# A change to a kernel

A Trainium2 kernel in raw Bass. Each change is traced through the code before it is run; then its result is given, and at the end why.

## The inputs

The reference program's inputs, by name, type and shape:

~~~text
x: float32 [4, 512, 128]
ctx_1024: float32 [4, 154, 128]
mask_Bx1xSxS2_ik1: int32 [4, 1, 512, 154]
L0_attn_Wk: float32 [128, 128]
L0_attn_Wq: float32 [128, 128]
L0_attn_Wv: float32 [128, 128]
L0_xattn_wq: float32 [128, 128]
L0_xattn_bq: float32 [128]
L0_xattn_wk: float32 [128, 128]
L0_xattn_bk: float32 [128]
L0_xattn_wv: float32 [128, 128]
L0_xattn_bv: float32 [128]
L0_xattn_wo: float32 [128, 128]
L0_xattn_bo: float32 [128]
L0_ffn_Wq: float32 [128, 128]
L0_ffn_bq: float32 [128]
L0_ffn_Wk: float32 [128, 128]
L0_ffn_bk: float32 [128]
L0_ffn_Wv: float32 [128, 128]
L0_ffn_bv: float32 [128]
L0_ffn_Wo: float32 [128, 128]
L0_ffn_bo: float32 [128]
L0_ffn_Wg: float32 [128, 8]
L0_ffn_bg: float32 [8]
L0_ffn_W1: float32 [8, 128, 512]
L0_ffn_b1: float32 [8, 512]
L0_ffn_W2: float32 [8, 512, 128]
L0_ffn_b2: float32 [8, 128]
L0_ffn_g1: float32 [128]
L0_ffn_be1: float32 [128]
L0_ffn_g2: float32 [128]
L0_ffn_be2: float32 [128]
~~~

## The kernel

This version passes the check below. Parts that the changes do not touch are left out, as marked.

~~~python
from contextlib import ExitStack
import numpy as np
import concourse.bass as bass
from concourse import mybir
F32 = mybir.dt.float32
F32R = mybir.dt.float32r
BF16 = mybir.dt.bfloat16
I32 = mybir.dt.int32
ALU = mybir.AluOpType
ACT = mybir.ActivationFunctionType
AX = mybir.AxisListType
P = 128
B = 4
S = 512
T = S // P
D = 128
# ... lines 17 to 19 left out
G = H // HG
# ... lines 21 to 23 left out
NE = 8
FF = 512
FC = FF // P
NJ = NE * FC
# ... lines 28 to 32 left out
ROW_XBQ, ROW_XBK, ROW_FBQ, ROW_FBK, ROW_G1, ROW_BE1 = range(NJ, NJ + 6)
NROWS = NJ + 6
COL_FBQR, COL_FBKR = NROWS, NROWS + 1
VEC_XBV, VEC_XBO, VEC_FBV, VEC_FBO, VEC_G2, VEC_BE2 = range(6)
def shape_constants():
# ... lines 38 to 64 left out
    misc[:, 8:8 + T * NE] = np.tile(NE - np.arange(NE), T)[None, :]
    return dict(eye=eye, tri=tri, sel=sel, rep=rep, rot=rot, cos=cos, sin=sin, misc=misc)
class Own:
# ... lines 68 to 70 left out
        self.n += 1
        return ins.then_inc(self.sem, 1)
    def wait(self):
# ... lines 74 to 96 stand in the diff
        if name == label:
            return range(n, n + count)
        n += count
    assert label == "all" and n == NJ, (label, n)
    return range(NJ)
def gap_downs(label):
    js = gap_chunks(label)
    flush = label in MOE_FLUSH or label == "all"
    prior = js.start > 0 and not any(gap_chunks(f).stop == js.start for f in MOE_FLUSH)
    first = js.start - 1 if prior else js.start
    return range(first, js.stop if flush else max(js.stop - 1, first))
# ... lines 108 to 122 stand in the diff
        def sb(name, shape, dt=F32):
            return stack.enter_context(nc.sbuf_tensor(name, shape, dt))
        def sem(name):
# ... lines 126 to 137 left out
        rank = misc[:, 8:8 + T * NE].rearrange("p (t e) -> p t e", t=T)
# ... lines 139 to 143 left out
        wg = sb("wg", [P, NE])
        w1 = sb("w1", [P, NE, FF])
        w2 = sb("w2", [P, NJ, D])
        b2 = sb("b2", [NE, D])
        cols = sb("cols", [P, NROWS + 2])
        vecs = sb("vecs", [P, 6, D])
        bg = sb("bg", [P, NE])
# ... lines 151 to 198 left out
        x2 = sb("x2", [P, T, D])
# ... lines 200 to 202 left out
        gt = sb("gt", [P, 10, T, NE])
        gs = sb("gs", [P, 9, T])
        comb = sb("comb", [P, T, NE])
        combT = sb("combT", [NE, S])
# ... lines 207 to 211 left out
        banks = stack.enter_context(nc.psum_tensor("banks", [P, 8, 512], F32))
        bank = [banks[:, i, :] for i in range(8)]
        k = {name: sem(name) for name in (
# ... lines 215 to 224 left out
            "x_s1", "x_max", "x_q2_mm", "x_q2_act", "x_q2_dve", "x_s2", "x_exp", "x_st", "x_expt", "x_av", "x_ot",
            "o_turned", "on_ready", "on_turned", "onT_ready", "o_proj", "x2b_ready", "hat3b_ready",
            "f_proj", "f_vp", "f_rope", "f_full", "f_hi", "f_lo", "f_v", "f_st_mm", "f_qst0", "f_st", "f_s1", "f_max",
            "f_q2_mm", "f_q2", "f_s2", "f_exp", "f_av", "f_ot", "f_ot3",
            "g_logits", "g_biased", "g_shift", "g_exp", "g_comb", "g_turned", "combT_ready", "comb_stored", "comb_loaded",
            "h_ready", "h_act", "y_part", "y_scaled", "rT_added", "r_turned", "end_hat", "end_scaled",
# ... lines 231 to 233 left out
        def bc(v):
            return vecs[:, v, :].unsqueeze(1).to_broadcast([P, T, D])
        def blk(hh):
            return slice(BLK * hh, BLK * (hh + 1))
        A_BANKS = (1, 1, 2, 0)
        XQ_BANKS = (1, 2, 4, 5)
        XQ2_BANKS = (2, 3, 0, 1)
        X_SUM_BANKS = (3, 3, 3, 0)
        X_HEAD_BANKS = (4, 1, 2, 3)
        def a_scores(t):
            first = P if t == 1 else 0
            return bank[A_BANKS[t]][:, first:first + (t + 1) * P]
        def diagonal(hh):
# ... lines 247 to 250 left out
        def _(sp):
# ... lines 252 to 255 left out
            loads = [
# ... lines 257 to 264 left out
                (rows[ROW_B1:NJ, :], w["L0_ffn_b1"].rearrange("e (c p) -> (e c) p", p=P)),
# ... lines 266 to 273 left out
            expert_loads = [
                (w1[:], w["L0_ffn_W1"].rearrange("e d f -> d e f")),
                (w2[:], w["L0_ffn_W2"].rearrange("e (c p) d -> p (e c) d", p=P)),
            ]
            assert len(loads) == N_LOADS
# ... lines 279 to 285 left out
            def load_batch(b):
                if b < B:
                    sp.wait_ge(k["a_done"], b)
                    load_x(b)
                    sp.wait_ge(k["c_turned"], b)
                    load_ctx(b)
                    sp.wait_ge(k["mb_ready"], b)
                    load_mask(b)
            def load_comb(p, e):
                if NE * p + e:
                    sp.wait_ge(k["y_scaled"], NE * p + e)
                sp.dma_start(combB[:], comb_dram[p, e].partition_broadcast(P)).then_inc(k["comb_loaded"], 16)
# ... lines 298 to 301 left out
                sp.dma_start(dst, src).then_inc(k["loaded"], 16)
            load_ctx(0)
            load_mask(0)
# ... lines 305 to 318 stand in the diff
        @block.gpsimd
        def _(pool):
            for tile in (kbd, ktail, nm):
# ... lines 322 to 330 left out
            def rstd_of(n, b):
                pool.wait_ge(k[f"ln_var{n}"], b + 1)
                pool.tensor_tensor(rstd[:, n, :], ve[:, n, :], exponent, ALU.pow).then_inc(k[f"ln_rstd{n}"], 1)
            def add_experts(p, label):
                if p < 0:
                    return
                for e in gap_experts(label):
                    if p == B - 1 and e == NE - 1:
                        continue
                    pool.wait_ge(k["y_scaled"], NE * p + e + 1)
                    if e == 0:
                        if p:
                            pool.wait_ge(k["r_turned"], p)
                        pool.tensor_tensor(rT[:], x1T[:, p % 2, :], ys[:], ALU.add).then_inc(k["rT_added"], 1)
                    else:
                        pool.wait_ge(k["rT_added"], NE * p + e)
                        pool.tensor_tensor(rT[:], rT[:], ys[:], ALU.add).then_inc(k["rT_added"], 1)
            def tail(p):
                n = p + 1
                add_experts(p - 1, "ta")
                if n < B:
                    rstd_of(1, n)
                    pool.tensor_tensor(xab[:], xa[:], bc(VEC_XBO), ALU.add).then_inc(k["xab_ready"], 1)
                add_experts(p - 1, "tb")
                add_experts(p - 1, "tc")
                if p >= 0:
                    rstd_of(3, p)
                add_experts(p - 1, "td")
                add_experts(p - 1, "te")
                add_experts(p - 1, "tf")
            def gate_exp(p):
                pool.wait_ge(k["g_shift"], p + 1)
                pool.tensor_tensor(gs[:, 6, :], euler[:], gs[:, 5, :], ALU.pow).then_inc(k["g_exp"], 1)
            def end(p):
                pool.wait_ge(k["end_hat"], T * (p + 1))
# ... lines 366 to 383 stand in the diff
                pool.tensor_tensor(x2b[:, n % 2], x2[:], bc(VEC_BE2), ALU.add).then_inc(k["x2b_ready"], 1)
# ... lines 385 to 391 stand in the diff
            tail(-1)
            for n in range(B):
# ... lines 394 to 401 stand in the diff
        def _(act):
            def gelus(p, label):
                if p < 0:
                    return
                for j in gap_chunks(label):
                    act.wait_ge(k["h_ready"], NJ * p + j + 1)
                    if j >= 2:
                        act.wait_ge(k["y_part"], NJ * p + j - 1)
                    elif p:
                        act.wait_ge(k["y_part"], NJ * p)
                    act.activation(hT[:, j % 2, :], bank[h_bank(j)], ACT.Gelu,
                                   bias=cols[:, ROW_B1 + j:ROW_B1 + j + 1]).then_inc(k["h_act"], 1)
# ... lines 414 to 421 left out
            def a_probs_turned(n):
                if n:
                    act.wait_ge(k["f_av"], T * G * n)
                for t in range(T):
                    act.wait_ge(k["a_turned"], T * n + max(t, 1) + 1)
                    act.activation(pTa[:, t, 0:(t + 1) * P], a_scores(t), ACT.Copy).then_inc(k["a_probsT"], 1)
            def tail(p):
# ... lines 429 to 433 left out
                gelus(p - 1, "ta")
                gelus(p - 1, "tb")
                if after:
                    act.wait_ge(k["on_turned"], 2 * p + 2)
                    act.activation(onT[:], bank[4], ACT.Copy).then_inc(k["onT_ready"], 1)
                if ahead:
                    act.wait_ge(k["c_turned"], n + 1)
                    act.activation(ctxT[:], bank[0][:, 0:KC], ACT.Copy).then_inc(k["ctxT_ready"], 1)
                    act.wait_ge(k["m_turned"], n + 1)
                    act.activation(mT[:], bank[2].bitcast(BF16)[:, 0:S], ACT.Copy).then_inc(k["mT_ready"], 1)
                    act.activation(mTt[0:KT0, :], bank[2].bitcast(BF16)[0:KT0, S:2 * S], ACT.Copy).then_inc(k["mT_ready"], 1)
                gelus(p - 1, "tc")
# ... lines 446 to 449 left out
                gelus(p - 1, "td")
                if ahead:
# ... lines 452 to 456 left out
                    act.activation(hatT[:], bank[4], ACT.Copy).then_inc(k["ln_T1"], 1)
                gelus(p - 1, "te")
# ... lines 459 to 465 left out
                gelus(p - 1, "tf")
                if ahead:
                    for g in (0, 2):
                        act.wait_ge(k["x_qst_mm"], G * n + g + 1)
                        act.activation(qst[:, g, :], bank[XQ_BANKS[g]], ACT.Copy).then_inc(k["x_qst"], 1)
            def comb_turned(p):
# ... lines 472 to 488 stand in the diff
                    if g >= 2:
                        act.wait_ge(k["x_av"], G * n + g - 1)
                    for i in range(2):
                        act.wait_ge(k["x_s2"], 2 * G * n + 2 * g + i + 1)
                        a = PAIRS[1 - i][0]
                        act.activation(px[:, g % 2, 2 * i:2 * i + 2, :], banks[:, a:a + 2, :], ACT.Exp,
# ... lines 495 to 500 stand in the diff
                act.activation(onT[:], bank[0], ACT.Copy).then_inc(k["onT_ready"], 1)
                gelus(p, "w2")
                gelus(p, "w3")
                act.wait_ge(k["ln_turned2"], n + 1)
                act.activation(hatT[:], bank[0], ACT.Copy).then_inc(k["ln_T2"], 1)
                gelus(p, "w4")
                gelus(p, "w5a")
                act.wait_ge(k["f_full"], 2 * n + 1)
                act.activation(qhi[:], rope_f[:, 0, :], ACT.Copy).then_inc(k["f_hi"], 1)
                gelus(p, "w5b")
                act.wait_ge(k["f_full"], 2 * n + 2)
                act.activation(khi[:], rope_f[:, 1, :], ACT.Copy).then_inc(k["f_hi"], 1)
                act.wait_ge(k["f_st_mm"], 2 * G * n + 2)
                act.activation(kst[:, 0, :], bank[ST_BANKS[1]], ACT.Identity, bias=ones_row).then_inc(k["f_st"], 1)
                gelus(p, "w6")
            def self_attention(b):
                def copy_stacks(g):
                    act.wait_ge(k["f_st_mm"], 2 * (G * b + g) + 1)
                    act.activation(qst[:, g, :], bank[ST_BANKS[2 * g]], ACT.Copy).then_inc(k["f_st"], 1)
                    act.wait_ge(k["f_st_mm"], 2 * (G * b + g) + 2)
                    act.activation(kst[:, g, :], bank[ST_BANKS[2 * g + 1]], ACT.Identity, bias=ones_row).then_inc(k["f_st"], 1)
# ... lines 522 to 529 stand in the diff
                    for c in range(T):
                        for i in range(2):
                            act.wait_ge(k["f_s2"], NEXP * b + (g * T + c) * 2 + i + 1)
# ... lines 533 to 538 left out
                        if g and c == 0:
                            act.wait_ge(k["f_av"], T * G * b + g * T)
                            act.activation(ot[:, g - 1, :], bank[3], ACT.Copy).then_inc(k["f_ot"], 1)
            tail(-1)
            for n in range(B):
# ... lines 544 to 549 stand in the diff
        def _(dve):
            own = Own(dve, k["dve_own"])
            dve.wait_ge(k["front_loaded"], 16 * N_FRONT_LOADS)
# ... lines 553 to 574 left out
            def scale_experts(p, label):
                if p < 0:
                    return
                for e in gap_experts(label):
                    dve.wait_ge(k["y_part"], NJ * p + FC * (e + 1))
                    dve.wait_ge(k["comb_loaded"], 16 * (NE * p + e + 1))
                    if p or e:
                        dve.wait_ge(k["rT_added"], NE * p + e)
                    dve.tensor_tensor(ys[:], bank[Y_BANK], combB[:], ALU.mult).then_inc(k["y_scaled"], 1)
# ... lines 584 to 608 left out
            def tail(p):
# ... lines 610 to 617 left out
                scale_experts(p - 1, "ta")
# ... lines 619 to 635 left out
                scale_experts(p - 1, "tb")
                scale_experts(p - 1, "tc")
# ... lines 638 to 668 left out
                scale_experts(p - 1, "td")
                scale_experts(p - 1, "te")
# ... lines 671 to 674 left out
                scale_experts(p - 1, "tf")
# ... lines 676 to 679 left out
                if after:
                    gate_step(p, 0)
            def per_token(i):
                return gs[:, i, :].unsqueeze(2).to_broadcast([P, T, NE])
            def gate_step(p, i):
                flat = lambda j: gt[:, j]
                if i == 0:
                    dve.wait_ge(k["g_logits"], p + 1)
                    dve.tensor_tensor(flat(2), bank[3][:, 0:T * NE].rearrange("p (t e) -> p t e", e=NE),
                                      bg[:].unsqueeze(1).to_broadcast([P, T, NE]), ALU.add).then_inc(k["g_biased"], 1)
# ... lines 690 to 694 left out
                elif i == 2:
                    own.inc(dve.tensor_tensor(flat(3), flat(2), per_token(1), ALU.is_equal))
                elif i == 3:
                    own.inc(dve.tensor_tensor(flat(5), flat(3), rank, ALU.mult))
                elif i == 4:
                    own.inc(dve.reduce_max(gs[:, 2, :], flat(5), AX.X))
                elif i == 5:
                    own.inc(dve.tensor_tensor(flat(4), flat(5), per_token(2), ALU.is_equal))
                elif i == 6:
                    own.inc(dve.scalar_tensor_tensor(flat(8), flat(4), NEG, flat(2), ALU.mult, ALU.add))
                elif i == 7:
                    own.inc(dve.reduce_max(gs[:, 3, :], flat(8), AX.X))
                elif i == 8:
                    dve.tensor_tensor(gs[:, 5, :], gs[:, 3, :], gs[:, 1, :], ALU.subtract).then_inc(k["g_shift"], 1)
                    own.inc(dve.tensor_tensor(flat(6), flat(8), per_token(3), ALU.is_equal))
                elif i == 9:
                    own.inc(dve.tensor_tensor(flat(9), flat(6), rank, ALU.mult))
                elif i == 10:
                    own.inc(dve.reduce_max(gs[:, 4, :], flat(9), AX.X))
                elif i == 11:
                    own.inc(dve.tensor_tensor(flat(7), flat(9), per_token(4), ALU.is_equal))
                elif i == 12:
                    dve.wait_ge(k["g_exp"], p + 1)
                    own.inc(dve.tensor_scalar(gs[:, 0, :], gs[:, 6, :], 1.0, None, ALU.add))
                elif i == 13:
                    own.inc(dve.reciprocal(gs[:, 7, :], gs[:, 0, :]))
                elif i == 14:
                    own.inc(dve.tensor_tensor(gs[:, 8, :], gs[:, 6, :], gs[:, 7, :], ALU.mult))
                    own.inc(dve.tensor_tensor(flat(0), flat(4), per_token(7), ALU.mult))
                elif i == 15:
# ... lines 725 to 727 left out
            def end_step(p, i):
                rows_in = bank[Y_BANK].rearrange("p (t d) -> p t d", t=T)
                if i == 0:
                    dve.wait_ge(k["r_turned"], p + 1)
                    ln_stats(4, rows_in)
                elif i == 1:
                    ln_moments(4)
                else:
# ... lines 736 to 761 stand in the diff
                dve.wait_ge(k["x_kbd_act"], 2 * (n + 1))
                dve.wait_ge(k["x_kbd_dve"], 2 * (n + 1))
# ... lines 764 to 780 stand in the diff
                scale_experts(p, "w1")
                scale_experts(p, "w2")
                dve.wait_ge(k["xab_ready"], n + 1)
                dve.wait_ge(k["o_proj"], 2 * n + 1)
                own.inc(dve.tensor_tensor(x2[:].rearrange("p t d -> p (t d)"), bank[4],
                                          xab[:].rearrange("p t d -> p (t d)"), ALU.add))
                own.wait()
                ln_stats(2, x2)
                ln_moments(2)
                scale_experts(p, "w3")
                ln_rows(2, n, x2, hat3, k["ln_hat2"])
                scale_experts(p, "w4")
# ... lines 793 to 802 left out
                scale_experts(p, "w5a")
                scale_experts(p, "w5b")
                for i, hi, lo in ((0, qhi, qlo), (1, khi, klo)):
                    dve.wait_ge(k["f_hi"], 2 * n + i + 1)
                    dve.tensor_tensor(lo[:], rope_f[:, i, :], hi[:], ALU.subtract).then_inc(k["f_lo"], 1)
                dve.wait_ge(k["f_st_mm"], 2 * G * n + 1)
                dve.tensor_copy(qst[:, 0, :], bank[ST_BANKS[0]]).then_inc(k["f_qst0"], 1)
                scale_experts(p, "w6")
            def self_attention(b):
                def row_maxima(g, t):
                    for hh in range(HG):
                        dve.wait_ge(k["f_s1"], H * T * b + (g * T + t) * HG + hh + 1)
                        dve.tensor_reduce(nm[:, t, g, BLK * hh:BLK * hh + 1], bank[s1_bank(g, t, hh)],
# ... lines 816 to 821 stand in the diff
                dve.tensor_tensor(vf[:].rearrange("p t h c -> p (t h) c")[:, :, 0:DH],
                                  bank[3].rearrange("p (n d) -> p n d", d=DH),
                                  vecs[:, VEC_FBV, :].unsqueeze(1).to_broadcast([P, T, D]).rearrange("p t (h d) -> p t h d", d=DH),
# ... lines 825 to 860 left out
            tail(-1)
            for n in range(B):
# ... lines 863 to 875 stand in the diff
            end_step(B - 1, 2)
            dve.wait_ge(k["end_hat"], T * B)
# ... lines 878 to 882 left out
        def _(pe):
            pe.wait_ge(k["front_loaded"], 16 * N_FRONT_LOADS)
            def keep_warm(n, i):
                for _ in range(n):
                    pe.matmul(bank[i], eye_r[:], sel_r[:, 0].rearrange("p g q -> p (g q)"), start=True, stop=True)
# ... lines 888 to 898 stand in the diff
            def down(p, j):
                e, c = divmod(j, FC)
                if c == 0:
                    if e:
                        pe.wait_ge(k["y_scaled"], NE * p + e)
                    elif p:
                        pe.wait_ge(k["end_hat"], T * p)
                pe.wait_ge(k["h_act"], NJ * p + j + 1)
                pe.matmul(bank[Y_BANK], w2[:, FC * e + c, :], hT[:, j % 2, :], start=(c == 0),
                          stop=(c == FC - 1)).then_inc(k["y_part"], 1)
            def experts(p, label):
                if p < 0:
                    keep_warm(4 * len(gap_chunks(label)), H_BANKS[0])
                    return
                downs = gap_downs(label)
                for j in gap_chunks(label):
                    up(p, j)
                    if j - 1 in downs:
                        down(p, j - 1)
                if downs and (label in MOE_FLUSH or label == "all"):
                    down(p, downs[-1])
# ... lines 920 to 1007 left out
            def gate_logits(p):
                pe.wait_ge(k["ln_T3"], p + 1)
                for t in range(T):
                    ins = pe.matmul(bank[3][:, t * NE:(t + 1) * NE], x1T[:, p % 2, t * P:(t + 1) * P], wg[:], start=True, stop=True)
                ins.then_inc(k["g_logits"], 1)
            def turn_comb(p, i):
                pe.wait_ge(k["g_comb"], p + 1)
                for t in range(T):
                    ins = pe.transpose(bank[i][0:NE, t * P:(t + 1) * P], comb[:, t, :], eye[:])
                ins.then_inc(k["g_turned"], 1)
            def end_rows(p):
                tokens = lambda t: slice(t * P, (t + 1) * P)
                if p < B - 1:
                    pe.wait_ge(k["rT_added"], NE * (p + 1))
                    for t in range(T):
                        pe.matmul(bank[Y_BANK][:, tokens(t)], rT[:, tokens(t)], eye[:], start=(t == 0),
                                  stop=False, skip_group_check=True)
                    for t in range(T):
                        ins = pe.matmul(bank[Y_BANK][:, tokens(t)], combT[:, tokens(t)], b2[:], start=False,
                                        stop=True, skip_group_check=True)
                else:
                    pe.wait_ge(k["y_scaled"], NE * (p + 1))
                    for t in range(T):
                        pe.matmul(bank[Y_BANK][:, tokens(t)], combT[:, tokens(t)], b2[:], start=(t == 0),
                                  stop=False, skip_group_check=True)
                    for t in range(T):
                        pe.matmul(bank[Y_BANK][:, tokens(t)], ys[:, tokens(t)], eye[:], start=False,
                                  stop=False, skip_group_check=True)
                    pe.wait_ge(k["rT_added"], NE * (p + 1) - 1)
                    for t in range(T):
                        ins = pe.matmul(bank[Y_BANK][:, tokens(t)], rT[:, tokens(t)], eye[:], start=False,
                                        stop=True, skip_group_check=True)
                ins.then_inc(k["r_turned"], 1)
            def tail(p):
# ... lines 1042 to 1047 left out
                experts(p - 1, "ta")
# ... lines 1049 to 1060 left out
                experts(p - 1, "tb")
# ... lines 1062 to 1066 left out
                experts(p - 1, "tc")
# ... lines 1068 to 1071 left out
                experts(p - 1, "td")
# ... lines 1073 to 1075 left out
                experts(p - 1, "te")
# ... lines 1077 to 1081 left out
                    turn_rows(3, p, on, 3)
                experts(p - 1, "tf")
                if ahead:
# ... lines 1085 to 1107 stand in the diff
                    for h, i in enumerate((a, c)):
# ... lines 1109 to 1122 stand in the diff
                        ins = pe.matmul(bank[XQ2_BANKS[g]][:, t * P:(t + 1) * P], nm[:, t, g, :], eye_r[:], start=False,
                                        stop=(t == T - 1), skip_group_check=True)
                    ins.then_inc(k["x_q2_mm"], 1)
                def x_sums(g):
                    pe.wait_ge(k["x_exp"], 2 * (G * n + g + 1))
                    pe.wait_ge(k["x_expt"], G * n + g + 1)
                    acc = bank[X_SUM_BANKS[g]]
                    if 0 < g < G - 1:
                        pe.wait_ge(k["x_ot"], G * n + g)
                    for hh in range(HG):
                        pe.matmul(acc[blk(hh), :], vx[:, HG * g + hh, :], px[:, g % 2, hh, :], start=True,
                                  stop=False, skip_group_check=True)
                    pe.matmul(acc, vxt[:, g, :], pxt[:, g % 2, :], start=False, stop=True,
                              skip_group_check=True).then_inc(k["x_av"], 1)
                for g in range(G):
                    for i in range(2):
                        if g:
                            pe.wait_ge(k["x_exp"], 2 * (G * n + g - 1) + i + 1)
                        elif i:
                            pe.wait_ge(k["x_q2_dve"], 3 * n + 2)
                        pair = PAIRS[1 - i]
                        for q in range(2):
                            pe.matmul(bank[pair[q]], eye_b[:], mT[:], start=True, stop=False, skip_group_check=True)
                        if g == 0:
                            pe.wait_ge(k["x_q2_act"], n + 1)
                        elif g == 1:
                            pe.wait_ge(k["x_q2_dve"], 3 * n + 3)
                        for q in range(2):
                            ins = pe.matmul(bank[pair[q]], kbd[:, g, 2 * i + q, 0:P], q2st[:, g, :], start=False,
                                            stop=True, skip_group_check=True)
                        ins.then_inc(k["x_s2"], 1)
                    if g:
                        pe.wait_ge(k["x_expt"], G * n + g)
                    else:
                        pe.wait_ge(k["x_ktail"], HG * (n + 1))
                    pe.matmul(bank[2], rep_b[0:BLK, :], mTt[:], start=True, stop=False, skip_group_check=True)
                    pe.matmul(bank[2], ktail[:, g, :], q2st[:, g, :], start=False, stop=True,
# ... lines 1160 to 1165 stand in the diff
                for t in range(T):
                    turn_heads(t, X_HEAD_BANKS[t])
                experts(p, "w1")
                turn_normalised(n, 0, 0)
                experts(p, "w2")
                project_heads(n, 0, wx[:, 3, :], 4)
                experts(p, "w3")
                turn_rows(2, n, hat3, 0)
                experts(p, "w4")
                pe.wait_ge(k["ln_T2"], n + 1)
                for i in range(2):
                    pe.matmul(bank[1 + 2 * i], wf[:, i, :], hatT[:], start=True, stop=True).then_inc(k["f_proj"], 1)
                    pe.matmul(bank[2 + 2 * i], wfr[:, i, :], hatT[:], start=True, stop=True).then_inc(k["f_proj"], 1)
                experts(p, "w5a")
                experts(p, "w5b")
                pe.wait_ge(k["f_lo"], 2 * n + 2)
                for i in range(4):
                    stack_part(n, 0, i)
                experts(p, "w6")
            def stack_part(b, g, i):
                ins = pe.matmul(bank[ST_BANKS[2 * g + i // 2]], sel_r[:, i, g, :], (qhi, qlo, khi, klo)[i][:],
                                start=(i % 2 == 0), stop=(i % 2 == 1))
                if i % 2:
                    ins.then_inc(k["f_st_mm"], 1)
            def self_attention(b):
# ... lines 1191 to 1200 left out
                    pe.matmul(bank[s1_bank(g, t, hh)], qst[blk(hh), g, t * P:(t + 1) * P], kst[blk(hh), g, :],
                              start=True, stop=True).then_inc(k["f_s1"], 1)
                def q2(g):
# ... lines 1204 to 1209 stand in the diff
                                        stop=(t == T - 1), skip_group_check=True)
                    ins.then_inc(k["f_q2_mm"], 1)
                def s2(g, c, i):
# ... lines 1213 to 1215 left out
                    if i == 0 and (g < G - 1 or b == B - 1):
                        keep_warm(1, 4)
# ... lines 1218 to 1231 left out
                pe.wait_ge(k["f_st"], (2 * G - 1) * b + 1)
                pe.wait_ge(k["f_qst0"], b + 1)
                for t in range(T):
                    for i in range(2):
# ... lines 1236 to 1257 stand in the diff
                        ga, ta = divmod((g + 1) * T + c + 1, T)
                        for i in range(2):
                            if i and g * T + c == 0:
                                pe.wait_ge(k["f_st"], (2 * G - 1) * (b + 1))
# ... lines 1262 to 1267 left out
                            if ga < G:
                                s1(ga, ta, 2 * i)
                                s1(ga, ta, 2 * i + 1)
# ... lines 1271 to 1278 left out
                        if g == G - 1 and b + 1 < B:
# ... lines 1280 to 1282 left out
                            elif c == 1:
                                front_keys_queries(b + 1)
                            elif c == 2:
# ... lines 1286 to 1300 left out
            pe.wait_ge(k["setup_done"], 1)
            tail(-1)
            for n in range(B):
# ... lines 1304 to 1314 stand in the diff
    "L0_ffn_bk", "L0_ffn_Wv", "L0_ffn_bv", "L0_ffn_Wo", "L0_ffn_bo", "L0_ffn_Wg", "L0_ffn_bg", "L0_ffn_W1",
    "L0_ffn_b1", "L0_ffn_W2", "L0_ffn_b2", "L0_ffn_g1", "L0_ffn_be1", "L0_ffn_g2", "L0_ffn_be2",
]
def kernel(**inputs):
# ... lines 1319 to 1332 left out
    comb = nc.dram_tensor("gate_weights", (B, NE, S), F32, kind="Internal").ap()
# ... lines 1334 to 1337 left out
~~~

## The check

Each version is built for the chip and then run in the instruction-level simulator with its race detector on. The run must end, and the outputs must be finite and agree with the reference within bounds. A version can fail by a data race, a semaphore race, a deadlock, NaN or inf, wrong values, a read of memory that it has not written, or a refusal by the build. The simulator fills memory that was never written with NaN and refuses most reads of bytes that still belong to an earlier tile.

## Change 1, to the kernel above

~~~diff
--- before.py
+++ after.py
@@ -74,23 +74,25 @@
         if self.n:
             self.eng.wait_ge(self.sem, self.n)
 H_BANKS, Y_BANK = (6, 5), 7
-SINGLE_BANK = 4
 NEXP = 2 * G * T
 PAIRS = ((0, 1), (4, 5), (2, 3))
 UNITS = [(t, g) for t in range(T) for g in range(G)]
-COMB_POS = 12
 RING = 3
 RING_ORDER = [(0, t, hh) for t in range(T) for hh in range(HG)]
 for _g in range(G):
     _next = [(_g + 1, t, hh) for t in range(T) for hh in range(HG) if _g + 1 < G]
     RING_ORDER += _next[:2] + [(_g,)] + _next[2:]
-ST_BANKS = (3, 4, 5, 6, 7, 4, 5, 6)
+ST_BANKS = (3, 4, 5, 3, 4, 5, 6, 7)
 N_FRONT_LOADS = 6
 N_LOADS = 16 + 6 + 7
-MOE_GAPS = (("x0", 0), ("x1", 1), ("x2", 1), ("x3", 1), ("xq", 1),
-            ("w0", 1), ("w1", 1), ("w2", 2), ("w3", 4), ("w4", 2), ("w5a", 2), ("w5b", 2), ("w6", 2),
-            ("ta", 1), ("tb", 2), ("tc", 2), ("td", 3), ("te", 2), ("tf", 2))
-MOE_FLUSH = ("w6", "tf")
+MOE_GAPS = (("w0", 2), ("w1", 2), ("w2", 2), ("w3", 3), ("w4", 2), ("w5a", 2), ("w5b", 2), ("w6", 1),
+            ("o0", 1), ("o1", 1), ("o2", 1), ("o3", 1),
+            ("ta", 1), ("tb", 2), ("tc", 2), ("td", 2), ("te", 1), ("tf", 0),
+            ("x0", 1), ("x1", 1), ("x2", 1), ("x3", 1), ("xq", 0))
+MOE_FLUSH = ("o3", "xq")
+X_GAPS = ("x0", "x1", "x2", "x3", "xq")
+X_GAP_AT = {3: "x0", 7: "x1", 11: "x2", 15: "x3"}
+ONE_H_BANK = ("o0", "o1", "o2", "o3", "x0", "x1", "x2", "x3")
 def gap_chunks(label):
     n = 0
     for name, count in MOE_GAPS:
@@ -108,15 +110,18 @@
 def gap_experts(label):
     return [j // FC for j in gap_downs(label) if j % FC == FC - 1]
 def h_bank(j):
-    return H_BANKS[0] if j < SINGLE_BANK else H_BANKS[j % 2]
+    for label in ONE_H_BANK:
+        if j in gap_chunks(label):
+            return H_BANKS[0]
+    return H_BANKS[j % 2]
+def h_free(j):
+    return max([i + 1 for i in range(j) if h_bank(i) == h_bank(j)], default=0)
+EXPERTS_BEFORE_F = gap_chunks("o3").stop // FC
+assert EXPERTS_BEFORE_F * FC == gap_chunks("o3").stop
 def s1_bank(g, t, hh):
     return RING_ORDER.index((g, t, hh)) % RING
 def q2_bank(g):
     return RING_ORDER.index((g,)) % RING
-def unit_pos(u):
-    return u + (u >= COMB_POS)
-def units_done_at(pos):
-    return min(len(UNITS), pos + 1 - (pos >= COMB_POS))
 def build(nc, x, ctx_in, mask, w, consts, comb_dram, out):
     stack = ExitStack()
     with stack:
@@ -305,14 +310,15 @@
             for dst, src in expert_loads:
                 sp.dma_start(dst, src).then_inc(k["experts_loaded"], 16)
             load_batch(1)
+            load_batch(2)
             for p in range(B):
                 sp.wait_ge(k["combT_ready"], p + 1)
                 sp.dma_start(comb_dram[p], combT[:]).then_inc(k["comb_stored"], 16)
                 sp.wait_ge(k["comb_stored"], 16 * (p + 1))
-                load_comb(p, 0)
-                load_batch(p + 2)
-                for e in range(1, NE):
+                for e in range(NE):
                     load_comb(p, e)
+                    if e == EXPERTS_BEFORE_F:
+                        load_batch(p + 3)
                 sp.wait_ge(k["out_ready"], p + 1)
                 sp.dma_start(out[p].rearrange("(t p) d -> p t d", p=P), outb[:]).then_inc(k["out_stored"], 16)
             sp.wait_ge(k["out_stored"], 16 * B)
@@ -366,18 +372,19 @@
                 pool.tensor_tensor(outb[:], outb[:], bc(VEC_G2), ALU.mult).then_inc(k["end_scaled"], 1)
                 pool.wait_ge(k["end_scaled"], p + 1)
                 pool.tensor_tensor(outb[:], outb[:], x2b[:, p % 2], ALU.add).then_inc(k["out_ready"], 1)
+            def finish(p):
+                rstd_of(4, p)
+                end(p)
             def cross(n):
                 p = n - 1
-                if p >= 1:
-                    rstd_of(4, p - 1)
+                for label in X_GAPS:
+                    add_experts(p - 1, label)
+                if n + 1 < B:
+                    rstd_of(0, n + 1)
                 if p >= 0:
                     gate_exp(p)
                 if p >= 1:
-                    end(p - 1)
-                for label in ("x0", "x1", "x2", "x3", "xq"):
-                    add_experts(p, label)
-                if n + 1 < B:
-                    rstd_of(0, n + 1)
+                    finish(p - 1)
                 for label in ("w0", "w1", "w2"):
                     add_experts(p, label)
                 rstd_of(2, n)
@@ -385,7 +392,7 @@
                 add_experts(p, "w3")
                 pool.wait_ge(k["ln_turned2"], n + 1)
                 pool.tensor_tensor(hat3[:], hat3[:], bc(VEC_FBO), ALU.add).then_inc(k["hat3b_ready"], 1)
-                for label in ("w4", "w5a", "w5b", "w6"):
+                for label in ("w4", "w5a", "w5b", "w6", "o0", "o1", "o2", "o3"):
                     add_experts(p, label)
             rstd_of(0, 0)
             pool.wait_ge(k["loaded"], 16 * N_LOADS)
@@ -394,8 +401,9 @@
                 cross(n)
                 tail(n)
             gate_exp(B - 1)
-            rstd_of(4, B - 2)
-            end(B - 2)
+            for label in X_GAPS:
+                add_experts(B - 2, label)
+            finish(B - 2)
             add_experts(B - 1, "all")
             rstd_of(4, B - 1)
         @block.scalar
@@ -472,17 +480,11 @@
                 act.wait_ge(k["g_turned"], p + 1)
                 if p:
                     act.wait_ge(k["comb_stored"], 16 * p)
-                bnk = PAIRS[COMB_POS % 3][0] if p < B - 1 else 0
-                act.activation(combT[:], bank[bnk][0:NE, :], ACT.Copy).then_inc(k["combT_ready"], 1)
+                act.activation(combT[:], bank[H_BANKS[0]][0:NE, :], ACT.Copy).then_inc(k["combT_ready"], 1)
             def cross(n):
                 p = n - 1
-                gelus(p, "x0")
-                gelus(p, "x1")
-                gelus(p, "x2")
-                if p >= 0:
-                    comb_turned(p)
-                gelus(p, "x3")
-                gelus(p, "xq")
+                for label in X_GAPS:
+                    gelus(p - 1, label)
                 act.wait_ge(k["x_q2_mm"], G * n + 1)
                 act.activation(q2st[:, 0, :], bank[XQ2_BANKS[0]], ACT.Copy).then_inc(k["x_q2_act"], 1)
                 for g in range(G):
@@ -495,6 +497,8 @@
                                        scale=SCALE_H).then_inc(k["x_exp"], 1)
                     act.wait_ge(k["x_st"], G * n + g + 1)
                     act.activation(pxt[:, g % 2, :], bank[2], ACT.Exp, scale=SCALE_H).then_inc(k["x_expt"], 1)
+                if p >= 0:
+                    comb_turned(p)
                 gelus(p, "w0")
                 gelus(p, "w1")
                 act.wait_ge(k["on_turned"], 2 * n + 1)
@@ -522,8 +526,12 @@
                 def copy_q2(g):
                     act.wait_ge(k["f_q2_mm"], G * b + g + 1)
                     act.activation(q2st[:, g, :], bank[q2_bank(g)], ACT.Copy).then_inc(k["f_q2"], 1)
+                gelus(b - 1, "o0")
+                gelus(b - 1, "o1")
                 copy_stacks(1)
                 copy_stacks(2)
+                gelus(b - 1, "o2")
+                gelus(b - 1, "o3")
                 copy_q2(0)
                 copy_stacks(3)
                 for g in range(G):
@@ -544,6 +552,8 @@
                 cross(n)
                 self_attention(n)
                 tail(n)
+            for label in X_GAPS:
+                gelus(B - 2, label)
             comb_turned(B - 1)
             gelus(B - 1, "all")
         @block.vector
@@ -736,26 +746,17 @@
                     if p:
                         dve.wait_ge(k["out_stored"], 16 * p)
                     ln_rows(4, p, rows_in, outb, k["end_hat"])
-            GATE_STEPS = ((1,), (2, 3), (4, 5), (6,), (7, 8), (9, 10), (11,), (12, 13), (14,), (15, 16))
-            END_STEPS = {0: 0, 1: 1, 3: 2}
             def cross(n):
                 p = n - 1
                 for u, (t, g) in enumerate(UNITS):
-                    pos = unit_pos(u)
-                    a = PAIRS[pos % 3][0]
+                    a = PAIRS[u % 3][0]
                     dve.wait_ge(k["x_s1"], len(UNITS) * n + u + 1)
                     dve.tensor_reduce(
                         nm[:, t, g, :].rearrange("p (b h c) -> p b h c", b=2, h=2)[:, :, :, 0],
                         banks[:, a:a + 2, 0:2 * KC].rearrange("p b (h k) -> p b h k", h=2),
                         AX.X, ALU.max, negate=True).then_inc(k["x_max"], 1)
-                    if p >= 1 and u in END_STEPS:
-                        end_step(p - 1, END_STEPS[u])
-                    if p >= 0 and u < len(GATE_STEPS):
-                        for i in GATE_STEPS[u]:
-                            gate_step(p, i)
-                    for label, at in (("x0", 4), ("x1", 8), ("x2", 12)):
-                        if u == at:
-                            scale_experts(p, label)
+                    if u in X_GAP_AT:
+                        scale_experts(p - 1, X_GAP_AT[u])
                 for g in (2, 3, 1):
                     dve.wait_ge(k["x_q2_mm"], G * n + g + 1)
                     dve.tensor_copy(q2st[:, g, :], bank[XQ2_BANKS[g]]).then_inc(k["x_q2_dve"], 1)
@@ -764,17 +765,21 @@
                 for hh in range(HG):
                     dve.tensor_copy(ktail[blk(hh), :, BLK * hh:BLK * hh + KT0],
                                     kbd[blk(hh), :, hh, P:KC]).then_inc(k["x_ktail"], 1)
-                scale_experts(p, "x3")
-                scale_experts(p, "xq")
+                scale_experts(p - 1, "xq")
                 if n + 1 < B:
                     dve.wait_ge(k["x_loaded"], 16 * (n + 2))
                     ln_stats(0, xin)
                     ln_moments(0)
                 for g in range(G):
+                    if p >= 0:
+                        for i in ((1, 2, 3, 4, 5), (6, 7, 8, 9, 10, 11), (12, 13, 14, 15, 16), ())[g]:
+                            gate_step(p, i)
                     dve.wait_ge(k["x_av"], G * n + g + 1)
                     dve.tensor_copy(ot[:, g, :], bank[X_SUM_BANKS[g]]).then_inc(k["x_ot"], 1)
                     if g == 0 and n + 1 < B:
                         ln_rows(0, n + 1, xin, hat1, k["ln_hat0"])
+                    if g and p >= 1:
+                        end_step(p - 1, g - 1)
                 scale_experts(p, "w0")
                 for t in range(T):
                     normalise_heads(t, n, 0, X_HEAD_BANKS[t])
@@ -816,6 +821,8 @@
                                           AX.X, ALU.max, negate=True).then_inc(k["f_max"], 1)
                 for t in range(T):
                     row_maxima(0, t)
+                for label in ("o0", "o1", "o2", "o3"):
+                    scale_experts(b - 1, label)
                 row_maxima(1, 0)
                 row_maxima(1, 1)
                 dve.wait_ge(k["f_vp"], b + 1)
@@ -863,13 +870,12 @@
                 cross(n)
                 self_attention(n)
                 tail(n)
-            end_step(B - 2, 0)
-            for i in range(1, 9):
+            for i in range(1, 17):
                 gate_step(B - 1, i)
-            end_step(B - 2, 1)
-            end_step(B - 2, 2)
-            for i in range(9, 17):
-                gate_step(B - 1, i)
+            for label in X_GAPS:
+                scale_experts(B - 2, label)
+            for i in range(3):
+                end_step(B - 2, i)
             scale_experts(B - 1, "all")
             end_step(B - 1, 0)
             end_step(B - 1, 1)
@@ -888,11 +894,12 @@
             def up(p, j):
                 e, c = divmod(j, FC)
                 if j:
-                    pe.wait_ge(k["h_act"], NJ * p + (j if j <= SINGLE_BANK else j - 1))
+                    pe.wait_ge(k["h_act"], NJ * p + h_free(j))
                 else:
                     if p:
                         pe.wait_ge(k["h_act"], NJ * p)
                     pe.wait_ge(k["ln_T3"], p + 1)
+                    pe.wait_ge(k["combT_ready"], p + 1)
                     pe.wait_ge(k["experts_loaded"], 32)
                 pe.matmul(bank[h_bank(j)], w1[:, e, c * P:(c + 1) * P], x1T[:, p % 2, :], start=True,
                           stop=True).then_inc(k["h_ready"], 1)
@@ -1085,23 +1092,15 @@
                     x_query_stacks(n)
                 if after:
                     gate_logits(p)
-                if p >= 1:
-                    end_rows(p - 1)
             def cross(n):
                 p = n - 1
                 pe.wait_ge(k["x_qst"], G * (n + 1))
                 for u, (t, g) in enumerate(UNITS):
-                    pos = unit_pos(u)
-                    a, c = PAIRS[pos % 3]
+                    a, c = PAIRS[u % 3]
                     if u == 2 and p >= 0:
                         pe.wait_ge(k["g_biased"], p + 1)
-                    if pos >= 3:
-                        pe.wait_ge(k["x_max"], len(UNITS) * n + units_done_at(pos - 3))
-                    if pos == COMB_POS + 3 and p >= 0:
-                        pe.wait_ge(k["combT_ready"], p + 1)
-                    if pos == COMB_POS + 1 and p >= 0:
-                        pe.wait_ge(k["x_max"], len(UNITS) * n + units_done_at(COMB_POS - 3))
-                        turn_comb(p, PAIRS[COMB_POS % 3][0])
+                    if u >= 3:
+                        pe.wait_ge(k["x_max"], len(UNITS) * n + u - 2)
                     for i in (a, c):
                         pe.matmul(bank[i][:, 0:2 * KC], eye_b[:], mb[:, t, :].unsqueeze(1).to_broadcast([P, 2, KC]),
                                   start=True, stop=False, skip_group_check=True)
@@ -1109,14 +1108,13 @@
                         ins = pe.matmul(bank[i][:, 0:2 * KC], qst[:, g, t * P:(t + 1) * P], kbd[:, g, 2 * h:2 * h + 2, :],
                                         start=False, stop=True, skip_group_check=True)
                     ins.then_inc(k["x_s1"], 1)
-                    for label, at in (("x0", 3), ("x1", 7), ("x2", 11), ("x3", 15)):
-                        if u == at:
-                            experts(p, label)
+                    if u in X_GAP_AT:
+                        experts(p - 1, X_GAP_AT[u])
                 for g in range(G):
                     if g % 2 == 0:
                         pe.wait_ge(k["x_max"], len(UNITS) * n + (14, 15)[g // 2])
                     pe.matmul(bank[XQ2_BANKS[g]], eye_r[:], qst[:, g, :], start=True, stop=False, skip_group_check=True)
-                experts(p, "xq")
+                experts(p - 1, "xq")
                 pe.wait_ge(k["x_max"], len(UNITS) * (n + 1))
                 for g in (0, 2, 3, 1):
                     for t in range(T):
@@ -1160,6 +1158,10 @@
                               skip_group_check=True).then_inc(k["x_st"], 1)
                     if g:
                         x_sums(g - 1)
+                    if g == 1 and p >= 1:
+                        end_rows(p - 1)
+                if p >= 0:
+                    turn_comb(p, H_BANKS[0])
                 x_sums(G - 1)
                 experts(p, "w0")
                 pe.wait_ge(k["x_ot"], G * (n + 1))
@@ -1204,6 +1206,7 @@
                     wait_slot(RING_ORDER.index((g,)))
                     pe.wait_ge(k["f_max"], H * T * b + (g + 1) * H)
                     dst = bank[q2_bank(g)]
+                    keep_warm(1, q2_bank(g))
                     pe.matmul(dst, eye_r[:], qst[:, g, :], start=True, stop=False, skip_group_check=True)
                     for t in range(T):
                         ins = pe.matmul(dst[:, t * P:(t + 1) * P], nm[:, t, g, :], eye_r[:], start=False,
@@ -1236,22 +1239,23 @@
                         s1(0, t, 2 * i)
                         s1(0, t, 2 * i + 1)
                         if t in (1, 2):
-                            if t == 2 and i == 0 and b:
-                                pe.wait_ge(k["y_scaled"], NE * (b - 1) + EXPERTS_BEFORE_F)
+                            if t == 2:
+                                pe.wait_ge(k["f_st"], (2 * G - 1) * b + i + 1)
                             stack_part(b, t, 2 * i)
                             stack_part(b, t, 2 * i + 1)
-                            keep_warm(1, 3)
                         else:
-                            keep_warm(3, 3)
+                            experts(b - 1, ("o0", "o1", "o2", "o3")[i + 2 * (t == 3)])
                 pe.wait_ge(k["f_st"], (2 * G - 1) * b + 3)
                 s1(1, 0, 0)
                 s1(1, 0, 1)
                 q2(0)
                 s1(1, 0, 2)
                 s1(1, 0, 3)
+                if b:
+                    pe.wait_ge(k["y_scaled"], NE * (b - 1) + EXPERTS_BEFORE_F)
                 for i in range(4):
                     stack_part(b, 3, i)
-                pe.wait_ge(k["f_st"], (2 * G - 1) * b + 6)
+                pe.wait_ge(k["f_st"], (2 * G - 1) * b + 5)
                 for g in range(G):
                     pe.wait_ge(k["f_q2"], G * b + g + 1)
                     for c in range(T):
@@ -1304,11 +1308,12 @@
                 cross(n)
                 self_attention(n)
                 tail(n)
-            turn_comb(B - 1, 0)
+            for label in X_GAPS:
+                experts(B - 2, label)
+            end_rows(B - 2)
+            turn_comb(B - 1, H_BANKS[0])
             experts(B - 1, "all")
             end_rows(B - 1)
-EXPERTS_BEFORE_F = gap_chunks("w6").stop // FC
-assert EXPERTS_BEFORE_F * FC == gap_chunks("w6").stop
 _WEIGHTS = [
     "L0_attn_Wk", "L0_attn_Wq", "L0_attn_Wv", "L0_xattn_wq", "L0_xattn_bq", "L0_xattn_wk", "L0_xattn_bk",
     "L0_xattn_wv", "L0_xattn_bv", "L0_xattn_wo", "L0_xattn_bo", "L0_ffn_Wq", "L0_ffn_bq", "L0_ffn_Wk",
~~~

### Trace

1. Hunks in diff order.
   - Constants: `SINGLE_BANK`, `COMB_POS` go; `ST_BANKS` becomes (3,4,5,3,4,5,6,7); `MOE_GAPS`, `MOE_FLUSH` are redrawn; `X_GAPS`, `X_GAP_AT`, `ONE_H_BANK` are new.
   - Helpers: `h_bank` by label, `h_free`, `EXPERTS_BEFORE_F` moved; `unit_pos`, `units_done_at` go.
   - SP: `load_batch(2)` early, later batches after expert `EXPERTS_BEFORE_F`.
   - Pool: x labels now serve `p - 1`; `finish`; o labels added; epilogue.
   - ACT: `combT` read from bank 6; x gelus for `p - 1`; o gelus around `copy_stacks`; epilogue.
   - DVE: x scales for `p - 1`; gate and end steps moved to the x_av loop; o scales after `row_maxima(0, t)`; epilogue.
   - PE: `up` waits `h_free` and `combT_ready`; `end_rows`, `turn_comb` moved; o experts in the s1 loop; stack waits on `f_st`; `keep_warm` into the q2 bank; epilogue.

2. Chunk numbers. Counts: w0 0–1, w1 2–3, w2 4–5, w3 6–8, w4 9–10, w5a 11–12, w5b 13–14, w6 15, o0 16, o1 17, o2 18, o3 19, ta 20, tb 21–22, tc 23–24, td 25–26, te 27, tf none, x0 28, x1 29, x2 30, x3 31, xq none. With `FF = 512`, FC = 4 and NJ = 32, so the assert in `gap_chunks` holds. `gap_chunks("o3").stop` is 20, so `EXPERTS_BEFORE_F` is 5 and the new assert holds.

3. `gap_downs` by hand; the flush stops are 20 and 32.
   - w5b: 12–13. w6: start 15, prior, range(14, 15). So neither contains 15.
   - o0: range(15, 16), expert 3. o1: range(16, 17), no expert. o3: 18–19, expert 4.
   - ta: start 20 equals a flush stop, so first is 20 and the range is empty.
   - te: 26. tf: range(27, 27), empty. x0: 27, expert 6. x3: range(30, 31).
   - xq: start 32, and xq's own stop is 32, so `not any(gap_chunks(f).stop == js.start ...)` is false, first is 32 and the range is (32, 32). Chunk 31 belongs to the downs of no label in `MOE_GAPS`. Step 7 returns to this.

4. Do the hidden banks stay exclusive? Chunk 15 uses bank 5 (odd, not in `ONE_H_BANK`). Stack g=1 writes banks 5 and 3 at t=1, after o0, whose `down(15)` waits `h_act` 16, so bank 5 has been read. Bank 3 held stack 0's q half, released by `f_qst0`, which is waited for above the loop. Stack g=2 writes 4 (after f_st 7b+1, the copy of kst 0) and 5 (after 7b+2, the copy of qst 1). These close. `up(16)` uses bank 6: `h_free(16)` is 15, from chunk 14, so it waits for that gelu. `up(17)` waits `h_act` 17 counts, chunk 16's gelu; sound. Where `f_vp` is written into bank 3 is left out, so that order is not settled here.

5. `comb` in bank 6. `turn_comb(p, 6)` follows `g_comb`; DVE issues steps 12–16 at g=2 ahead of its wait on `x_av` for g=2, and PE has issued `x_sums(1)` by then. Step 12 needs `g_exp`, which Pool reaches after `rstd_of(0, n + 1)`, whose variance DVE computes before the loop. No cycle shows. `up(p, 0)` waits `combT_ready`, so bank 6 is read before chunk 0 overwrites it. The new `keep_warm(1, q2_bank(g))` stands after `wait_slot` and is overwritten by a `start=True` matmul on the same queue.

6. Can PE finish o1 while DVE is in its first row maxima? Take b=1, so p=0.
   - PE loop: t=0, i=0 issues s1(0,0,0), s1(0,0,1), then `experts(0, "o0")`: `up(16)`, `down(15)`. `down(15)` has c=3 and waits only `h_act` 16.
   - i=1 issues s1(0,0,2), s1(0,0,3), then `experts(0, "o1")`: `up(17)`, then `down(16)`. Here e=4, c=0, so `pe.wait_ge(k["y_scaled"], NE * p + e)` asks for 4.
   - y_scaled so far: experts 0, 1, 2 are scaled from w-labels (downs 3, 7, 11). Expert 3 has its last down at 15, so `gap_experts("o0")` alone holds it. The count stands at 3.
   - DVE reaches that scale only at `for label in ("o0", "o1", "o2", "o3"): scale_experts(b - 1, label)`, which stands after `for t in range(T): row_maxima(0, t)`.
   - `row_maxima(0, 1)` waits `f_s1` at H*T*b + 1*HG + hh + 1, a matmul of s1(0,1,hh). PE issues s1(0,1,..) only after t=0's o1.
   
   Could another engine raise `y_scaled`? Only the ys multiply in `scale_experts` increments it, on DVE. Could DVE pass `row_maxima(0, 1)`? At t=0 PE has issued only the four s1 of t=0 for this batch, so the count is four short of the wait for the last head and short of the first too. Could PE issue beyond its wait? The Trainium skill's reorder window covers only weight loads pulled ahead, and MATMULs stay in program order. A semaphore wait on the queue holds the later s1 matmuls. PE waits for DVE, and DVE waits for PE: a closed cycle at b=1, on every schedule. At b=0 p is negative, so `experts` only warms and `scale_experts` returns; the first batch passes this point.

7. Independently, chunk 31 (step 3): if the cycle were absent, `down(0, 31)` would never be issued. `rT_added` for p=0 would stop at 7, and `end_rows(0)` in `cross(2)` waits `NE * (p + 1)` = 8. PE's experts of p=1 begin after it, so nothing could supply the eighth count. That is a second hang, later than step 6.

8. Remaining places, briefly. SP's `load_batch(2)` waits on `a_done`, `c_turned` and `mb_ready` at 2; their increments are mostly left out, and nothing printed shows a cycle. `load_comb(0, e)` for e=4 would itself wait `y_scaled` 4 and merely joins the stuck engines. No new operand is of a form the build would refuse: bank 6 is read by ACT in `[0:NE, :]`, as bank 0 or 4 was.

9. Weighing. Two hangs follow from printed lines alone. The first is met in the second batch's self-attention: PE in `down(16)` against DVE in `row_maxima(0, 1)`. The unseen place of `f_vp` on bank 3 is only a possible race and is ranked below the certain cycle. The forecast is that the run stops with PE and DVE waiting on each other.

Verdict before the run: it deadlocks (chance of passing: 2 in 100).

### Result

The version failed with a data race.

~~~text
PsumBankConflict: PSUM bank conflict (core 0): PE WRITE(banks) and the earlier DVE READ(banks) both use PSUM bank 2, partitions 0-31, and nothing orders them: the earlier instruction is DVE instruction #89 and engine PE is only synchronized with DVE instructions through #88.
Prior Instruction I-1692 : DVE TensorReduce wait:S[x_s1]>=15 out=[dt.float32r@nm_set+1792:[[2048, 128], [32, 4]]] in=[dt.float32@banks_set+1024:[[4096, 128], [512, 2], [154, 2], [1, 154]]] op=AluOpType.max axis=AxisListType.X negate=True  update:S[x_max]++1
Current Instruction I-3659 :  PE Matmult wait:S[x_max]>=14 out=[dt.float32@banks_set+1024:[[4096, 128], [1, 512]]] in=[dt.float32r@qst_set:[[2048, 128], [1, 512]], dt.float32r@eye_r_set:[[128, 128], [1, 128]]] start_tensor_calc=True stop_tensor_calc=False tile_size=(128, 128) tile_position=(0, 0) 
~~~

## Trying a fix

The message sets a PE write of bank 2, `x_max` >= 14, against the DVE reduction that waits `x_s1` >= 15, unit 14. The old position skipped 12, so unit 14 used banks 0, 1. `PAIRS[u % 3]` moves it to banks 2, 3 and unit 15 to 0, 1; `(14, 15)[g // 2]` was left and stops one unit short for both pairs. The repair must supply 15 and 16. Moving units or banks would disturb other waits. The trace missed this race. Steps 6 and 7 still hold: expert 3 must be scaled before `row_maxima(0, 1)`, and `gap_downs("xq")` must not take its own stop for an earlier flush, so that chunk 31 is issued.

~~~diff
--- before.py
+++ after.py
@@ -105,5 +105,5 @@
     js = gap_chunks(label)
     flush = label in MOE_FLUSH or label == "all"
-    prior = js.start > 0 and not any(gap_chunks(f).stop == js.start for f in MOE_FLUSH)
+    prior = js.start > 0 and not any(f != label and gap_chunks(f).stop == js.start for f in MOE_FLUSH)
     first = js.start - 1 if prior else js.start
     return range(first, js.stop if flush else max(js.stop - 1, first))
@@ -822,6 +822,6 @@
                 for t in range(T):
                     row_maxima(0, t)
-                for label in ("o0", "o1", "o2", "o3"):
-                    scale_experts(b - 1, label)
+                    for label in (("o0", "o1"), (), (), ("o2", "o3"))[t]:
+                        scale_experts(b - 1, label)
                 row_maxima(1, 0)
                 row_maxima(1, 1)
@@ -1113,5 +1113,5 @@
                 for g in range(G):
                     if g % 2 == 0:
-                        pe.wait_ge(k["x_max"], len(UNITS) * n + (14, 15)[g // 2])
+                        pe.wait_ge(k["x_max"], len(UNITS) * n + (15, 16)[g // 2])
                     pe.matmul(bank[XQ2_BANKS[g]], eye_r[:], qst[:, g, :], start=True, stop=False, skip_group_check=True)
                 experts(p - 1, "xq")
~~~

Counts 15 and 16 cover units 14 and 15, the last readers of both pairs, and DVE reaches them without needing PE's next matmul. Expert 3 is scaled after the first row maxima, which frees `down(16)`. `xq` now yields range(31, 32), so `rT_added` reaches 8. The main risk is bank 5: chunk 27's gelu is no longer followed by its `down` before `x_query_stacks` writes `XQ_BANKS[3]`, and any ordering there rests on left-out lines. Chance of passing: 66 in 100.

The patched version passed the check.

The run confirms that the three edits together pass the check; none was tested alone, and the patched version was not run on a chip. The patch cures the fault. The g=2 and g=3 seeds now wait for unit 15's reduction, the last reader of their banks 0 and 1, and `down(31)` queues behind them. "must be scaled before `row_maxima(0, 1)`" is too strong: holding `down(16)` back past the last of s1(0, 3, ..) would break the cycle too, since DVE as changed scales only after all four row maxima. The forecast's bank 5 risk rested on left-out lines.

## Why change 1 failed

The deciding rule is in the message and in the Trainium skill's PSUM page: two engines may not access one bank and quadrant at once, and a collision is a hardware error with wrong reads. Before the change, `unit_pos` put units 13, 14 and 15 in pairs (2,3), (0,1) and (4,5), so the two counts were exact. A chip is harmed: the seed can also destroy scores not yet reduced.

The trace in hindsight. No step visited the unit loop of `cross`. Step 1 lists the hunks without `a, c = PAIRS[u % 3]`, and step 8 closes the rest "briefly". Step 8 is also wrong that ACT read the turned `comb` from "bank 0 or 4": `PAIRS[COMB_POS % 3][0]` is 0 and so is the other branch, though nothing turns on it. It was assumed that dropping the reserved position left the bank releases intact. Writing out units 13 to 15 beside the unchanged `pe.wait_ge` on `x_max` would have shown the two short counts.

The cycle of step 6 and the missing `down(0, 31)` of step 7 survive a recount against the printed lines. Neither was seen in a run: the conflict comes at n=0, before any expert work, and the patched version mends both. The error was in ranking them first; step 9 forecasts a stop in the second batch and weighs no possible race but the one on bank 3.

To carry over. When a change renumbers a rotation of PSUM banks, list which bank the last units occupy and recompute every unchanged wait constant that releases those banks to the next user.
